# A change to a kernel

A Trainium2 kernel in Tile for eight cores. Each change is traced through the code before it is run; then its result is given, and at the end why.

## The inputs

From the reference program:

~~~python
kernel_name = 'mk_seq_preln_d1_jaxref_r8_70b0e6'
~~~

The reference program's inputs, by name, type and shape, before any split over the cores:

~~~text
L0_attn_x: bfloat16 [1, 1024, 256]
L0_attn_Wq: bfloat16 [256, 256]
L0_attn_bq: bfloat16 [256]
L0_attn_Wk: bfloat16 [256, 256]
L0_attn_bk: bfloat16 [256]
L0_attn_Wv: bfloat16 [256, 256]
L0_attn_bv: bfloat16 [256]
L0_attn_Wo: bfloat16 [256, 256]
L0_attn_bo: bfloat16 [256]
L0_ffn_gate_w: bfloat16 [256, 768]
L0_ffn_up_w: bfloat16 [256, 768]
L0_ffn_down_w: bfloat16 [768, 256]
L0_ffn_gate_scale: bfloat16 [768]
L0_ffn_up_scale: bfloat16 [768]
L0_ffn_down_scale: bfloat16 [256]
~~~

## The kernel

This version passes the check below.

~~~python
import numpy as np
import ml_dtypes
from contextlib import ExitStack
import concourse.bass as bass
from concourse import mybir
BF = mybir.dt.bfloat16
F32 = mybir.dt.float32
I16 = mybir.dt.int16
ALU = mybir.AluOpType
ACTF = mybir.ActivationFunctionType
G8 = [list(range(8))]
ALL8 = ("core_a", "core_b", "hbm")
NH, E, FI = 16, 256, 768
def input_shard_spec():
    return {"L0_attn_x": (None, ALL8, None)}
def _const_tables():
    hm = np.zeros((128, 8, 128), np.float32)
    for p in range(128):
        hm[p, p // 16] = 1.0
    d = np.arange(128) % 16
    theta = np.power(10000.0, -(d // 2 * 2).astype(np.float64) / 16.0).astype(np.float32)
    sign = np.where(d % 2 == 0, -1.0, 1.0)
    slot = np.arange(128)
    per = []
    for r in range(8):
        mask = (slot[:, None] <= 8 * np.arange(16)[None, :] + r).astype(np.float64)
        ang = ((128 * r + slot)[None, :].astype(np.float32) * theta[:, None]).astype(np.float64)
        per.append(np.concatenate([np.cos(ang), np.sin(ang) * sign[:, None], mask], axis=1))
    b = lambda a: a.astype(ml_dtypes.bfloat16)
    cen = (np.eye(256) - 1.0 / 256).reshape(2, 128, 256).transpose(1, 0, 2).reshape(128, 512)
    return b(np.concatenate([hm.reshape(128, 1024), cen], axis=1)), b(np.concatenate(per, axis=0))
def kernel(tc, ins, outs):
    nc = tc.nc
    out = outs[0]
    hm_np, tab_np = _const_tables()
    hm_d = nc.inline_tensor(hm_np, name="head_tab")
    tab_d = nc.inline_tensor(tab_np, name="core_tab")
    V, S, P, G, SP = nc.vector, nc.scalar, nc.tensor, nc.gpsimd, nc.sync
    with ExitStack() as st:
        sb = st.enter_context(tc.sbuf_pool(name="sb", bufs=1))
        ps = st.enter_context(tc.psum_pool(name="ps", bufs=1))
        T = lambda shape, dt, name: sb.tile(shape, dt, name=name)
        B = lambda bank, shape, dt, name, off=0: ps.tile(shape, dt, name=name, offset=2048 * bank + off)
        st.enter_context(tc.manual_schedule())
        x_sb = T([128, E], BF, "x_sb"); xq_sb = T([128, E], BF, "xq_sb")
        tab = T([128, 272], BF, "tab"); ident = T([128, 128], BF, "ident"); hmc = T([128, 1536], BF, "hmc")
        hmx = hmc[:, 0:1024].rearrange("p (h q) -> p h q", h=8)
        cen = hmc[:, 1024:1536].rearrange("p (t e) -> p t e", t=2)
        wk = T([128, 2, E], BF, "wk"); wq = T([128, 2, E], BF, "wq")
        wv = T([128, 2, E], BF, "wv"); wo = T([128, 2, E], BF, "wo")
        brow = T([128, 3, E], BF, "brow"); brs = T([128, 2, E], BF, "brs"); borow = T([1, E], BF, "borow"); dsrow = T([1, E], BF, "dsrow"); gsrow = T([1, 2, 128], BF, "gsrow")
        fw = T([128, 768], BF, "fw")
        wt = lambda n: ins[n][:, :].rearrange("(t p) e -> p t e", p=128)
        row = lambda n: ins[n][:].rearrange("(o f) -> o f", o=1)
        V.memset(brow[:], 0.0)
        SP.dma_start(out=x_sb[:], in_=ins["L0_attn_x"][0])
        S.dma_start(out=wq[:], in_=wt("L0_attn_Wq"))
        S.dma_start(out=wk[:], in_=wt("L0_attn_Wk"))
        for i, b in enumerate(("bq", "bk", "bv")):
            G.dma_start(out=brow[0:1, i, :], in_=row("L0_attn_" + b))
        pid = SP.partition_id()
        S.dma_start(out=wv[:], in_=wt("L0_attn_Wv"))
        SP.dma_start(out=tab[:], in_=tab_d[bass.ds(pid * 128, 128), :])
        SP.dma_start(out=hmc[:], in_=hm_d[:, :])
        ti = SP.snap(pid * 3 // 4)
        SP.dma_start(out=fw[:, 0:256].rearrange("p (k c) -> p k c", k=2), in_=wt("L0_ffn_gate_w").rearrange("p k (t c) -> t p k c", t=6)[bass.ds(ti, 1)].rearrange("o p k c -> (o p) k c"))
        SP.dma_start(out=fw[:, 256:512].rearrange("p (k c) -> p k c", k=2), in_=wt("L0_ffn_up_w").rearrange("p k (t c) -> t p k c", t=6)[bass.ds(ti, 1)].rearrange("o p k c -> (o p) k c"))
        SP.dma_start(out=fw[:, 512:768], in_=ins["L0_ffn_down_w"][bass.ds(ti * 128, 128), :])
        SP.dma_start(out=wo[:], in_=wt("L0_attn_Wo"))
        SP.dma_start(out=gsrow[:, 0, :], in_=row("L0_ffn_gate_scale")[:, bass.ds(ti * 128, 128)])
        SP.dma_start(out=gsrow[:, 1, :], in_=row("L0_ffn_up_scale")[:, bass.ds(ti * 128, 128)])
        SP.dma_start(out=dsrow[:], in_=row("L0_ffn_down_scale"))
        SP.dma_start(out=borow[:], in_=row("L0_attn_bo"))
        mask = tab[:, 256:272]
        dz = T([128, 512], BF, "dz"); V.memset(dz[:], 0.0)
        mhalf = T([128, 1], F32, "mhalf"); V.memset(mhalf[:], -0.5)
        dum = T([128, 1], F32, "dum")
        S.activation(dum[:], mhalf[:], ACTF.Exp)
        onef = T([128, 128], BF, "onef"); V.memset(onef[:], 1.0)
        ones = onef[0:1, :]
        G.affine_select(out=ident[:], in_=onef[:], compare_op=ALU.is_equal, fill=0.0, base=0, pattern=[[-1, 128]], channel_multiplier=1)
        vp = T([128, NH, 17], BF, "vp")
        V.memset(vp[:, :, 16:17], 1.0)
        Pt = [T([128, 8, 128], BF, "P%d" % R) for R in range(8)]
        V.memset(Pt[4][:, :, 0:64], 0.0)
        V.memset(brs[:], 0.0)
        for R in (1, 2):
            V.memset(Pt[R][:, :, 0:16 * R], 0.0)
        dmy = B(7, [128, 512], F32, "dmy")
        def spin(n, w=512, d=None):
            for _ in range(n):
                P.matmul((d or dmy)[:, 0:w], lhsT=dz[:, 0:128], rhs=dz[:, 0:w], start=True, stop=True)
        def ln_stats(src, nm):
            stt = T([128, 6], F32, nm + "s"); mv = T([128, 2], F32, nm + "mv")
            ve = T([128, 1], F32, nm + "ve"); rs = T([128, 1], F32, nm + "rs")
            V.bn_stats(stt[:], src)
            V.bn_aggr(mv[:], stt[:])
            V.tensor_scalar(ve[:], mv[:, 1:2], 1e-5, None, ALU.add)
            G.tensor_tensor(rs[:], ve[:], mhalf[:], ALU.pow)
            return mv, rs
        def ln_apply(dst, src, st_):
            V.tensor_scalar(dst, src, st_[0][:, 0:1], st_[1][:], ALU.subtract, ALU.mult)
        swp = lambda ap: ap.rearrange("p (i s) -> p i s", s=2)[:, :, ::-1]
        def w_transpose(p, w, t):
            for k in range(2):
                P.transpose(p[:, k, :], w[:, t, k * 128:(k + 1) * 128], ident[:])
        def bias_mm(p, bi, half):
            for s in range(2):
                P.matmul(p[:, s, :], lhsT=(brs if s else brow)[:, bi, half * 128:half * 128 + 128], rhs=onef[:], start=(s == 0), stop=False, skip_group_check=True)
        def proj(p, wT, half):
            for s in range(2):
                for k in range(2):
                    P.matmul(p[:, s, :], lhsT=wT[half][s][:, k, :], rhs=xnT[:, k, :], start=False, stop=(k == 1), skip_group_check=True)
        kg = [T([128, 8, 128], BF, "kg%d" % i) for i in range(2)]
        qg = [T([128, 128], BF, "qg%d" % i) for i in range(2)]
        vg = T([128, 8, NH * 17], BF, "vg")
        wgl = T([128, 8, 768], BF, "wgl")
        ccm = tc.collective(replica_groups=G8, shared_outs=[xq_sb[:], kg[0][:], qg[0][:], qg[1][:], kg[1][:], vg[:], wgl[:]], sems=7)
        cc = ccm.__enter__()
        sems = cc.sems
        waits = []
        def bcast(dst, src, **kw):
            i = len(waits)
            waits.append((sems[i], cc.remote_dma_broadcast_einops(dst, src, remote_sem=sems[i], **kw), dst))
        def acquire(*ids):
            for i in ids:
                cc.wait_inc(waits[i][0], waits[i][1], acquire=[waits[i][2]])
        wTs = {n: [[T([128, 2, 128], BF, "%sT%d%d" % (n, t, s)) for s in range(2)] for t in range(2)] for n in ("wq", "wk")}
        def evac_half(n, t, p):
            S.copy(wTs[n][t][0][:], p[:])
            S.copy(wTs[n][t][1][:].rearrange("p k (i s) -> p k i s", s=2), p[:].rearrange("p k (i s) -> p k i s", s=2)[:, :, :, ::-1])
        spin(5)
        stk = ln_stats(x_sb[:], "lnk")
        xn = T([128, E], BF, "xn"); xnT = T([128, 2, 128], BF, "xnT")
        ln_apply(xn[:], x_sb[:], stk)
        V.tensor_copy(brs[0:1].rearrange("p k (i s) -> p (k i) s", s=2), swp(brow[0:1, 0:2, :].rearrange("p k f -> p (k f)")))
        pwT = [B(i, [128, 2, 128], BF, "pw%d" % i) for i in range(4)]
        wl = (("wq", 0, wq), ("wk", 0, wk), ("wq", 1, wq), ("wk", 1, wk))
        def w_prep(i):
            n, t, w = wl[i]
            w_transpose(pwT[i], w, t)
            evac_half(n, t, pwT[i])
        w_prep(0)
        spin(1, 256)
        w_prep(1)
        w_prep(2)
        pq = [B(4, [128, 2, 128], F32, "pq0"), B(0, [128, 2, 128], F32, "pq1")]
        pk = [B(5, [128, 2, 128], F32, "pk0"), B(1, [128, 2, 128], F32, "pk1")]
        xp = B(6, [128, 2, 128], BF, "xp")
        for k in range(2):
            P.transpose(xp[:, k, :], xn[:, k * 128:(k + 1) * 128], ident[:])
        V.tensor_copy(xnT[:], xp[:])
        bcast(xq_sb[:], x_sb[:], rearrange="R (c S) f -> S (R c) f", sizes={"c": 16, "S": 8})
        for R in (3, 5):
            V.memset(Pt[R][:, :, 0:16 * R], 0.0)
        for R in (7, 6):
            G.memset(Pt[R][:, :, 0:16 * R], 0.0)
        w_prep(3)
        bias_mm(pq[0], 0, 0)
        bias_mm(pk[0], 1, 0)
        kT = [T([128, 128], BF, "kT%d" % i) for i in range(2)]
        qs = [T([128, 8, 16], BF, "qs%d" % i) for i in range(2)]
        t_ = {}
        def rmul(p, nm):
            t_[nm] = T([128, 2, 128], BF, "r" + nm)
            V.tensor_tensor(t_[nm][:], p[:], tab[:, 0:256].rearrange("p (s q) -> p s q", s=2), ALU.mult)
        def radd(dst, nm):
            r = (lambda ap: ap.rearrange("p (c s) -> p c s", s=8)) if nm[0] == "q" else (lambda ap: ap)
            V.tensor_tensor(dst, r(t_[nm][:, 0, :]), r(t_[nm][:, 1, :]), ALU.add)
        A2A = dict(rearrange="R p (S c) -> S p (R c)", sizes={"S": 8, "c": 16})
        qbd = [[T([128, 4, 128], BF, "qbd%d%d" % (i, g)) for g in range(2)] for i in range(2)]
        def expand(half):
            for hg in range(2):
                V.tensor_tensor(qbd[half][hg][:], qg[half][:].unsqueeze(1).broadcast_to([128, 4, 128]), hmx[:, 4 * hg:4 * hg + 4, :], ALU.mult)
        proj(pq[0], wTs["wq"], 0)
        rmul(pq[0], "q0")
        proj(pk[0], wTs["wk"], 0)
        rmul(pk[0], "k0")
        radd(qs[0][:].rearrange("p s c -> p c s"), "q0")
        radd(kT[0][:], "k0")
        bcast(qg[0][:], qs[0][:].rearrange("p s c -> p (s c)"), **A2A)
        bcast(kg[0][:], kT[0][:], repeat="R p f -> S p R f")
        wvT = T([128, 2, E], BF, "wvT"); woT = T([128, 2, E], BF, "woT"); woc = T([128, 2, E], BF, "woc")
        pwv = B(6, [128, 2, 2, 128], BF, "pwv")
        for t in range(2):
            w_transpose(pwv[:, t], wv, t)
        S.copy(wvT[:].rearrange("p k (t f) -> p t k f", t=2), pwv[:])
        bias_mm(pq[1], 0, 1)
        bias_mm(pk[1], 1, 1)
        proj(pq[1], wTs["wq"], 1)
        rmul(pq[1], "q1")
        proj(pk[1], wTs["wk"], 1)
        rmul(pk[1], "k1")
        pv = B(3, [128, E], F32, "pv")
        P.matmul(pv[:], lhsT=onef[:], rhs=brow[:, 2, :], start=True, stop=False)
        for k in range(2):
            P.matmul(pv[:], lhsT=xnT[:, k, :], rhs=wvT[:, k, :], start=False, stop=(k == 1))
        S.copy(vp[:, :, 0:16], pv[:].rearrange("p (h d) -> p h d", d=16))
        bcast(vg[:], vp[:].rearrange("p h d -> p (h d)"), repeat="R p f -> S p R f")
        acquire(1, 2)
        expand(0)
        radd(qs[1][:].rearrange("p s c -> p c s"), "q1")
        radd(kT[1][:], "k1")
        bcast(qg[1][:], qs[1][:].rearrange("p s c -> p (s c)"), **A2A)
        bcast(kg[1][:], kT[1][:], repeat="R p f -> S p R f")
        pwo = B(0, [128, 2, 2, 128], BF, "pwo"); pwc = B(1, [128, 2, E], F32, "pwc")
        for t in range(2):
            w_transpose(pwo[:, t], wo, t)
        for k in range(2):
            for t in range(2):
                P.matmul(pwc[:, k, :], lhsT=wo[:, t, k * 128:(k + 1) * 128], rhs=cen[:, t, :], start=(t == 0), stop=(t == 1))
        S.copy(woT[:].rearrange("p k (t f) -> p t k f", t=2), pwo[:])
        S.copy(woc[:], pwc[:])
        pgs = B(5, [128, 385], F32, "pgs")
        scl = T([128, 384], BF, "scl"); usb = T([128, 1], F32, "usb")
        P.matmul(pgs[:, 0:128], lhsT=ones, rhs=gsrow[:, 0, :], start=True, stop=True)
        P.matmul(pgs[:, 128:384], lhsT=ones, rhs=dsrow[:], start=True, stop=True)
        P.matmul(pgs[:, 384:385], lhsT=gsrow[:, 1, :], rhs=ones[:, 0:1], start=True, stop=True)
        V.tensor_copy(scl[:], pgs[:, 0:384])
        V.tensor_copy(usb[:], pgs[:, 384:385])
        acquire(0)
        px = B(7, [128, E], F32, "px")
        sx = T([128, 6], F32, "sx"); mx = T([128, 2], F32, "mx"); xbc = T([128, E], BF, "xbc")
        def x_bo(p):
            P.matmul(p, lhsT=ones, rhs=borow[:], start=True, stop=False)
            P.matmul(p, lhsT=ident[:], rhs=xq_sb[:], start=False, stop=True)
        x_bo(px[:])
        po = [B(6, [128, 8, 17], F32, "po0"), None]
        def po_zero(half):
            P.matmul(po[half][:].rearrange("p h d -> p (h d)"), lhsT=dz[:, 0:128], rhs=dz[:, 0:136], start=True, stop=True)
        fe = T([128, 768], BF, "fe"); fq = T([128, 768], BF, "fq")
        f2 = lambda t: t[:, 0:256].rearrange("p (k c) -> p k c", k=2)
        round_ops = [
            lambda: V.tensor_scalar(fe[:].bitcast(I16), fw[:].bitcast(I16), 0x7F80, None, ALU.bitwise_and),
            lambda: V.tensor_scalar(fe[:], fe[:], 2.0 ** -6, 24.0, ALU.max, ALU.mult),
            lambda: V.tensor_tensor(fw[:], fw[:], fe[:], ALU.add),
            lambda: V.tensor_tensor(fw[:], fw[:], fe[:], ALU.subtract),
            lambda: V.tensor_tensor(f2(fq), f2(fw), scl[:, 0:128].unsqueeze(1).broadcast_to([128, 2, 128]), ALU.mult),
            lambda: V.tensor_copy(fq[:, 256:512], fw[:, 256:512]),
            lambda: V.scalar_tensor_tensor(fq[:, 512:768], fw[:, 512:768], usb[:], scl[:, 128:384], ALU.mult, ALU.mult),
        ]
        chunks = [(0, c) for c in ((4,), (0,), (1, 7), (2, 6), (3, 5))] + [(1, c) for c in ((0,), (1, 7), (2, 6), (3, 5), (4,))]
        SLB = (4, 2, 0)
        sviews = {}
        def smm(c):
            half, Rs = chunks[c]
            one = Rs == (4,)
            Sp = B(SLB[c % 3], [128, 2, 256 if one else 512], F32, "S%d" % c)
            off = 0
            views = []
            for R in Rs:
                w = 128 - 16 * R
                for hg in range(2):
                    P.matmul(Sp[:, hg, off:off + 4 * w].rearrange("p (h q) -> p h q", h=4), lhsT=kg[half][:, R, :],
                             rhs=qbd[half][hg][:, :, 16 * R:], start=True, stop=True)
                views.append((R, Sp[:, :, off:off + 4 * w].rearrange("p g (h q) -> p g h q", h=4)))
                off += 4 * w
            sviews[c] = views
        def exps(c):
            for R, v in sviews[c]:
                S.activation(Pt[R][:, :, 16 * R:].rearrange("p (g h) q -> p g h q", g=2), v, ACTF.Exp, scale=0.25)
        def masks(c):
            for R, v in sviews[c]:
                dg = Pt[R][:, :, 16 * R:16 * R + 16]
                V.tensor_tensor(dg, dg, mask.unsqueeze(1).broadcast_to([128, 8, 16]), ALU.mult)
        def scores(c):
            smm(c); exps(c); masks(c)
        def pvs(c):
            half, Rs = chunks[c]
            for R in Rs:
                for h in range(8):
                    P.matmul(po[half][:, h, :], lhsT=Pt[R][:, h, :], rhs=vg[:, R, (half * 8 + h) * 17:(half * 8 + h + 1) * 17],
                             start=False, stop=True, skip_group_check=True)
        oT = T([128, 2, 128], BF, "oT")
        def normalise(half):
            rd = T([128, 8], F32, "rd%d" % half); on = T([128, 8, 16], BF, "on%d" % half)
            V.reciprocal(rd[:], po[half][:, :, 16])
            V.tensor_tensor(on[:], po[half][:, :, 0:16], rd[:].unsqueeze(2).broadcast_to([128, 8, 16]), ALU.mult)
            return on
        def o_transpose(half, on):
            P.transpose(op[half], on[:].rearrange("p h d -> p (h d)"), ident[:])
            V.tensor_copy(oT[:, half, :], op[half])
        scores(0)
        V.bn_stats(sx[:], px[:])
        V.bn_aggr(mx[:], sx[:])
        V.tensor_scalar(xbc[:], px[:], mx[:, 0:1], None, ALU.subtract)
        scores(1)
        po_zero(0)
        round_ops[0](); round_ops[1]()
        scores(2)
        acquire(4)
        expand(1)
        acquire(3)
        scores(3)
        pvs(0)
        round_ops[2]()
        acquire(5)
        scores(4)
        pvs(1)
        round_ops[3]()
        scores(5)
        pvs(2)
        for f in round_ops[4:]:
            f()
        po[1] = B(7, [128, 8, 17], F32, "po1")
        po_zero(1)
        bcast(wgl[:], fq[:], repeat="R p f -> S p R f")
        scores(6)
        pvs(3)
        acquire(6)
        ccm.__exit__(None, None, None)
        yg = T([128, 8, E], BF, "yg")
        cc2 = st.enter_context(tc.collective(replica_groups=G8, shared_outs=[yg[32 * a:32 * a + 32] for a in range(4)], sems=4))
        smm(7)
        exps(7)
        pvs(4)
        on0 = normalise(0)
        masks(7)
        smm(8)
        exps(8)
        t6 = B(6, [128, 512], F32, "t6")
        op = [t6[:, 256:320].bitcast(BF), None]
        pw = t6[:, 0:256]
        pvs(5)
        o_transpose(0, on0)
        masks(8)
        scores(9)
        pc = B(5, [128, 2, 128], F32, "pc")
        pvs(6)
        x_bo(pw)
        def x1c(lhs, rhs, first=False, last=False):
            for k in range(2):
                P.matmul(pc[:, k, :], lhsT=lhs[:, k * 128:k * 128 + 128], rhs=rhs, start=first and k == 0, stop=last, skip_group_check=True)
        x1c(xbc, ident[:], first=True)
        pvs(7)
        P.matmul(pw, lhsT=oT[:, 0, :], rhs=woT[:, 0, :], start=False, stop=True, skip_group_check=True)
        x1c(woc[:, 0], oT[:, 0, :])
        pvs(8)
        S.activation(dum[:], Pt[4][:, 0, 127:128], ACTF.Silu)
        pvs(9)
        dmy = B(1, [128, 512], F32, "dmy1")
        op[1] = B(4, [128, 128], BF, "op1")[:]
        spin(2, 512, dmy)
        on1 = normalise(1)
        o_transpose(1, on1)
        spin(1, 512, dmy)
        P.matmul(pw, lhsT=oT[:, 1, :], rhs=woT[:, 1, :], start=False, stop=True, skip_group_check=True)
        x1c(woc[:, 1], oT[:, 1, :], last=True)
        spin(1, 512, dmy)
        hT = T([128, 2, 128], BF, "hT")
        S.copy(hT[:], pc[:])
        rs2 = ln_stats(pw, "ln2")[1]
        wsl = (wgl[:, 0:3:2], wgl[:, 3:5], wgl[:, 6:7], wgl[:, 7:8])
        fbank, tbank = (2, 3, 0, 1), (4, 5, 7, 2)
        y = T([128, E], BF, "y")
        pgu = []
        for g, w in enumerate(wsl):
            n = w.shape[1]
            pgu.append(B(fbank[g], [128, 2, n, 128], F32, "pgu%d" % g))
            for u in range(2):
                for k in range(2):
                    P.matmul(pgu[g][:, u], lhsT=hT[:, k, :], rhs=w[:, :, u * 256 + k * 128:u * 256 + (k + 1) * 128], start=(k == 0), stop=(k == 1))
        sgs, pfs = [], []
        for g, w in enumerate(wsl):
            n = w.shape[1]
            sg = T([128, n, 128], F32, "sg%d" % g); f = T([128, n, 128], BF, "f%d" % g)
            S.activation(sg[:], pgu[g][:, 0], ACTF.Silu, scale=rs2[:])
            V.scalar_tensor_tensor(f[:], pgu[g][:, 1], rs2[:], sg[:], ALU.mult, ALU.mult)
            sgs.append(f)
        def f_transpose(g):
            n = wsl[g].shape[1]
            pf = B(tbank[g], [128, n, 128], BF, "pf%d" % g); fT = T([128, n, 128], BF, "fT%d" % g)
            for t in range(n):
                P.transpose(pf[:, t, :], sgs[g][:, t, :], ident[:])
            (S.copy if g < 3 else V.tensor_copy)(fT[:], pf[:])
            pfs.append(fT)
        def down(g):
            for t in range(wsl[g].shape[1]):
                P.matmul(pw, lhsT=pfs[g][:, t, :], rhs=wsl[g][:, t, 512:768], start=False, stop=True, skip_group_check=True)
        f_transpose(0)
        f_transpose(1)
        f_transpose(2)
        down(0)
        f_transpose(3)
        down(1)
        down(2)
        down(3)
        ys = [T([128, E], BF, "y%d" % a) for a in range(4)]
        i2 = []
        for a in range(4):
            rows = slice(32 * a, 32 * a + 32)
            (S.copy if a % 2 else V.tensor_copy)(ys[a][rows], pw[rows])
            i2.append(cc2.remote_dma_broadcast_einops(yg[rows], ys[a][rows, :], remote_sem=cc2.sems[a], repeat="R p f -> S p R f"))
        for a in range(4):
            rows = slice(32 * a, 32 * a + 32)
            cc2.wait_inc(cc2.sems[a], i2[a], acquire=[yg[rows]])
            SP.dma_start(out=out[0, 256 * a:256 * a + 256, :].rearrange("(j r) e -> j (r e)", r=8), in_=yg[rows].rearrange("p r e -> p (r e)"))
~~~

## The check

Each version is built for the chip and then run in the instruction-level simulator with its race detector on. The run must end, and the outputs must be finite and agree with the reference within bounds. A version can fail by a data race, a semaphore race, a deadlock, NaN or inf, wrong values, a read of memory that it has not written, or a refusal by the build. The simulator fills memory that was never written with NaN and refuses most reads of bytes that still belong to an earlier tile. Tile gives a tile its slot at its first write; tiles of one tag take their slots in the order in which the code first writes them, while other ready work may be reordered; a deadlock over slots is found when the kernel is built. The race detector takes semaphore waits and drains, with what follows from them, as order. Queue order serves between TensorE's matmuls and transposes, except in the row-tile case below; on another engine it does not order a compute instruction's write after an earlier compute instruction's read, whatever the distance. It also counts as data races, when nothing orders them, two engines on one PSUM bank and 32-partition quadrant, reads included; two matmuls from different row tiles of one tiling mode into one bank and quadrant; and two Pool instructions in which different Q7 cores both read or both write the same 16 partitions, the cores being counted from each operand's start partition. A wait on an engine's compute instruction covers its earlier compute instructions. Most reads of SBUF or PSUM bytes last written under another tensor's name are refused, padding included.

## Change 1, to the kernel above

~~~diff
--- before.py
+++ after.py
@@ -8,6 +8,7 @@
 I16 = mybir.dt.int16
 ALU = mybir.AluOpType
 ACTF = mybir.ActivationFunctionType
+NORM2_MAX = 240.0 ** 2
 G8 = [list(range(8))]
 ALL8 = ("core_a", "core_b", "hbm")
 NH, E, FI = 16, 256, 768
@@ -28,11 +29,13 @@
         per.append(np.concatenate([np.cos(ang), np.sin(ang) * sign[:, None], mask], axis=1))
     b = lambda a: a.astype(ml_dtypes.bfloat16)
     cen = (np.eye(256) - 1.0 / 256).reshape(2, 128, 256).transpose(1, 0, 2).reshape(128, 512)
-    return b(np.concatenate([hm.reshape(128, 1024), cen], axis=1)), b(np.concatenate(per, axis=0))
+    shm = np.where(np.arange(1031)[None, :] - 7 <= 8 * slot[:, None], 0.0, -1e30)
+    return b(shm), b(np.concatenate([hm.reshape(128, 1024), cen], axis=1)), b(np.concatenate(per, axis=0))
 def kernel(tc, ins, outs):
     nc = tc.nc
     out = outs[0]
-    hm_np, tab_np = _const_tables()
+    shm_np, hm_np, tab_np = _const_tables()
+    shm_d = nc.inline_tensor(shm_np, name="shifted_mask")
     hm_d = nc.inline_tensor(hm_np, name="head_tab")
     tab_d = nc.inline_tensor(tab_np, name="core_tab")
     V, S, P, G, SP = nc.vector, nc.scalar, nc.tensor, nc.gpsimd, nc.sync
@@ -72,6 +75,8 @@
         SP.dma_start(out=dsrow[:], in_=row("L0_ffn_down_scale"))
         SP.dma_start(out=borow[:], in_=row("L0_attn_bo"))
         mask = tab[:, 256:272]
+        negm = T([128, 1024], BF, "negm")
+        SP.dma_start(out=negm[:], in_=shm_d[:, bass.ds(7 - pid, 1024)])
         dz = T([128, 512], BF, "dz"); V.memset(dz[:], 0.0)
         mhalf = T([128, 1], F32, "mhalf"); V.memset(mhalf[:], -0.5)
         dum = T([128, 1], F32, "dum")
@@ -115,7 +120,8 @@
         qg = [T([128, 128], BF, "qg%d" % i) for i in range(2)]
         vg = T([128, 8, NH * 17], BF, "vg")
         wgl = T([128, 8, 768], BF, "wgl")
-        ccm = tc.collective(replica_groups=G8, shared_outs=[xq_sb[:], kg[0][:], qg[0][:], qg[1][:], kg[1][:], vg[:], wgl[:]], sems=7)
+        ng = T([128, 8, 32], BF, "ng")
+        ccm = tc.collective(replica_groups=G8, shared_outs=[xq_sb[:], kg[0][:], qg[0][:], qg[1][:], kg[1][:], vg[:], ng[:], wgl[:]], sems=8)
         cc = ccm.__enter__()
         sems = cc.sems
         waits = []
@@ -203,6 +209,9 @@
         radd(kT[1][:], "k1")
         bcast(qg[1][:], qs[1][:].rearrange("p s c -> p (s c)"), **A2A)
         bcast(kg[1][:], kT[1][:], repeat="R p f -> S p R f")
+        nrm = T([128, 32], BF, "nrm"); sq = [T([128, 128], BF, "sq%d" % i) for i in range(4)]
+        for i, v in enumerate((kT[0][:], kT[1][:], qs[0][:].rearrange("p s c -> p (s c)"), qs[1][:].rearrange("p s c -> p (s c)"))):
+            G.tensor_tensor(sq[i][:], v, v, ALU.mult)
         pwo = B(0, [128, 2, 2, 128], BF, "pwo"); pwc = B(1, [128, 2, E], F32, "pwc")
         for t in range(2):
             w_transpose(pwo[:, t], wo, t)
@@ -234,9 +243,10 @@
             lambda: V.tensor_scalar(fe[:].bitcast(I16), fw[:].bitcast(I16), 0x7F80, None, ALU.bitwise_and),
             lambda: V.tensor_scalar(fe[:], fe[:], 2.0 ** -6, 24.0, ALU.max, ALU.mult),
             lambda: V.tensor_tensor(fw[:], fw[:], fe[:], ALU.add),
-            lambda: V.tensor_tensor(fw[:], fw[:], fe[:], ALU.subtract),
+            lambda: (G.tensor_tensor(fw[:, 0:256], fw[:, 0:256], fe[:, 0:256], ALU.subtract),
+                     G.tensor_tensor(fw[:, 512:768], fw[:, 512:768], fe[:, 512:768], ALU.subtract),
+                     G.tensor_tensor(fq[:, 256:512], fw[:, 256:512], fe[:, 256:512], ALU.subtract)),
             lambda: V.tensor_tensor(f2(fq), f2(fw), scl[:, 0:128].unsqueeze(1).broadcast_to([128, 2, 128]), ALU.mult),
-            lambda: V.tensor_copy(fq[:, 256:512], fw[:, 256:512]),
             lambda: V.scalar_tensor_tensor(fq[:, 512:768], fw[:, 512:768], usb[:], scl[:, 128:384], ALU.mult, ALU.mult),
         ]
         chunks = [(0, c) for c in ((4,), (0,), (1, 7), (2, 6), (3, 5))] + [(1, c) for c in ((0,), (1, 7), (2, 6), (3, 5), (4,))]
@@ -272,6 +282,40 @@
                     P.matmul(po[half][:, h, :], lhsT=Pt[R][:, h, :], rhs=vg[:, R, (half * 8 + h) * 17:(half * 8 + h + 1) * 17],
                              start=False, stop=True, skip_group_check=True)
         oT = T([128, 2, 128], BF, "oT")
+        def safe_attention():
+            sm = T([128, 1024], F32, "sm"); pb = T([128, 1024], BF, "pb"); pbT = T([128, 8, 128], BF, "pbT")
+            rm = T([128, 1], F32, "rm"); nb = T([128, 1], F32, "nb")
+            for half in range(2):
+                pof = B(3, [128, 8, 17], F32, "pof%d" % half)
+                P.matmul(pof[:].rearrange("p h d -> p (h d)"), lhsT=dz[:, 0:128], rhs=dz[:, 0:136], start=True, stop=True)
+                for h in range(8):
+                    Sf = B(0, [128, 1024], F32, "Sf%d%d" % (half, h))
+                    for b in range(2):
+                        P.matmul(Sf[:, 512 * b:512 * b + 512], lhsT=qbd[half][h // 4][:, h % 4, :],
+                                 rhs=kg[half][:, 4 * b:4 * b + 4, :].rearrange("p r k -> p (r k)"), start=True, stop=True)
+                    for b in range(2):
+                        V.tensor_tensor(sm[:, 512 * b:512 * b + 512], Sf[:, 512 * b:512 * b + 512], negm[:, 512 * b:512 * b + 512], ALU.add)
+                    V.tensor_reduce(rm[:], sm[:], mybir.AxisListType.X, ALU.max)
+                    V.tensor_scalar(nb[:], rm[:], -0.25, None, ALU.mult)
+                    S.activation(pb[:], sm[:], ACTF.Exp, bias=nb[:], scale=0.25)
+                    ptf = B(2, [128, 8, 128], BF, "ptf%d%d" % (half, h))
+                    for R in range(8):
+                        P.transpose(ptf[:, R, :], pb[:, 128 * R:128 * R + 128], ident[:])
+                    V.tensor_copy(pbT[:], ptf[:])
+                    for R in range(8):
+                        P.matmul(pof[:, h, :], lhsT=pbT[:, R, :], rhs=vg[:, R, (half * 8 + h) * 17:(half * 8 + h + 1) * 17],
+                                 start=False, stop=True, skip_group_check=True)
+                rd = T([128, 8], F32, "rdf%d" % half); on = T([128, 8, 16], BF, "onf%d" % half)
+                V.reciprocal(rd[:], pof[:, :, 16])
+                V.tensor_tensor(on[:], pof[:, :, 0:16], rd[:].unsqueeze(2).broadcast_to([128, 8, 16]), ALU.mult)
+                opf = B(4, [128, 128], BF, "opf%d" % half)
+                P.transpose(opf[:], on[:].rearrange("p h d -> p (h d)"), ident[:])
+                V.tensor_copy(oT[:, half, :], opf[:])
+            x_bo(pw)
+            x1c(xbc, ident[:], first=True)
+            for half in range(2):
+                P.matmul(pw, lhsT=oT[:, half, :], rhs=woT[:, half, :], start=False, stop=True, skip_group_check=True)
+                x1c(woc[:, half], oT[:, half, :], last=half == 1)
         def normalise(half):
             rd = T([128, 8], F32, "rd%d" % half); on = T([128, 8, 16], BF, "on%d" % half)
             V.reciprocal(rd[:], po[half][:, :, 16])
@@ -286,6 +330,11 @@
         V.tensor_scalar(xbc[:], px[:], mx[:, 0:1], None, ALU.subtract)
         scores(1)
         po_zero(0)
+        pn = B(7, [128, 32], F32, "pn")
+        for i in range(4):
+            P.matmul(pn[:, 8 * i:8 * i + 8], lhsT=sq[i][:], rhs=hmx[:, :, 0], start=True, stop=True)
+        V.tensor_copy(nrm[:], pn[:])
+        bcast(ng[:], nrm[:], repeat="R p f -> S p R f")
         round_ops[0](); round_ops[1]()
         scores(2)
         acquire(4)
@@ -308,6 +357,19 @@
         scores(6)
         pvs(3)
         acquire(6)
+        nm = T([128, 32], BF, "nm"); nmx = T([16, 2], F32, "nmx"); okf = T([16, 1], BF, "okf"); thr = T([16, 1], F32, "thr")
+        flag = T([1, 1], mybir.dt.int32, "flag")
+        V.memset(thr[:], NORM2_MAX)
+        V.tensor_reduce(nm[:], ng[:].rearrange("p r c -> p c r"), mybir.AxisListType.X, ALU.max)
+        ptn = B(2, [16, 2, 128], BF, "ptn")
+        for i in range(2):
+            P.transpose(ptn[:, i, :], nm[:, 16 * i:16 * i + 16], ident[:])
+        V.tensor_reduce(nmx[:], ptn[:], mybir.AxisListType.X, ALU.max)
+        V.scalar_tensor_tensor(okf[:], nmx[:, 0:1], nmx[:, 1:2], thr[:], ALU.mult, ALU.is_le)
+        pfl = B(2, [1, 1], F32, "pfl")
+        P.matmul(pfl[:], lhsT=okf[:], rhs=onef[0:16, 0:1], start=True, stop=True)
+        V.tensor_copy(flag[:], pfl[:])
+        acquire(7)
         ccm.__exit__(None, None, None)
         yg = T([128, 8, E], BF, "yg")
         cc2 = st.enter_context(tc.collective(replica_groups=G8, shared_outs=[yg[32 * a:32 * a + 32] for a in range(4)], sems=4))
@@ -338,6 +400,7 @@
         pvs(8)
         S.activation(dum[:], Pt[4][:, 0, 127:128], ACTF.Silu)
         pvs(9)
+        fl = nc.values_load(flag[:], engines=[mybir.EngineType.PE, mybir.EngineType.Activation, mybir.EngineType.DVE], min_val=0, max_val=16)
         dmy = B(1, [128, 512], F32, "dmy1")
         op[1] = B(4, [128, 128], BF, "op1")[:]
         spin(2, 512, dmy)
@@ -346,6 +409,8 @@
         spin(1, 512, dmy)
         P.matmul(pw, lhsT=oT[:, 1, :], rhs=woT[:, 1, :], start=False, stop=True, skip_group_check=True)
         x1c(woc[:, 1], oT[:, 1, :], last=True)
+        with tc.If(fl < 16, preferred_fallthrough_block=False):
+            safe_attention()
         spin(1, 512, dmy)
         hT = T([128, 2, 128], BF, "hT")
         S.copy(hT[:], pc[:])
~~~

### Trace

1. The hunks in order.
   - `NORM2_MAX` = 57600.
   - `_const_tables` returns a third table `shm`, [128, 1031].
   - `kernel` registers it as `shm_d`.
   - `negm` [128, 1024] is loaded by SP at column `7 - pid`.
   - `ng` [128, 8, 32] joins `shared_outs`; `sems` goes from 7 to 8.
   - Pool forms four squares `sq[i]`; `nrm` is declared.
   - `round_ops[3]` becomes three Pool subtracts and the old copy entry goes.
   - `safe_attention` uses PSUM banks 0-1 (`Sf`), 2 (`ptf`), 3 (`pof`), 4 (`opf`), plus `pw` and `pc`.
   - `pn` in bank 7 feeds `nrm` and a broadcast.
   - After `acquire(6)` a flag is computed with `ptn` and `pfl` in bank 2; `acquire(7)` follows.
   - `values_load` loads `fl` on PE, Activation and DVE.
   - A `tc.If(fl < 16)` block holds `safe_attention()`.

2. Mask table. At core r, column j holds table column j + 7 - r, so the test is j - r <= 8*slot. `A2A` with `"p (c s) -> p c s"`, s=8, puts token 128R + 8c + r of the sequence at query slot 16R + c, which is 8*slot + r. Keys in `kg` are 128R + k. The mask is the causal condition. For r=0 the last column is 7 + 1023 = 1030, inside 1031; for r=7 the first is 0. The index is in bounds.

3. Does the new broadcast shift the wait indices? `bcast` calls in code order: 0 `xq_sb`, 1 `qg[0]`, 2 `kg[0]`, 3 `vg`, 4 `qg[1]`, 5 `kg[1]`, 6 `ng`, 7 `wgl`. `acquire(4)`, `(3)` and `(5)` keep their meaning. `acquire(6)` now precedes the read of `ng`, and `acquire(7)` precedes `ccm.__exit__` and every use of `wgl`. Eight increments meet eight semaphores; each semaphore has one waiter.

4. Squares. `G.tensor_tensor(sq[i][:], v, v, ALU.mult)` reads `kT` and `qs`, written by the `radd` calls above it, all in SBUF, so Pool touches no PSUM. All operands start at partition 0, so each Q7 core stays on its own partitions. The broadcasts only read the same sources. Legal.

5. `pn`. `hmx[:, :, 0]` is [128, 8], the head indicator; `sq[i]` is [128 features, 128 tokens]; the result is [128, 8] at columns 8i. Bank 7 held `px`, whose last read is the `xbc` subtraction, placed before `pn`. `po[1]`, also bank 7, is first written after `V.tensor_copy(nrm[:], pn[:])`. Each of the three tiles is finished before the next begins.

6. Round operations. The list now has six entries; `round_ops[4:]` is the gate multiply and the down multiply. `round_ops[3]` writes `fw[:, 0:256]`, `fw[:, 512:768]` in place and `fq[:, 256:512]` = fw - fe, the value the removed copy delivered. Each output column of `fq` is still written once before `bcast(wgl[:], fq[:], ...)`.

7. Flag. `nm` is the per-column maximum over the eight cores, columns 0-15 for keys and 16-31 for queries. `ptn` is [16, 2, 128] BF, the transposes' input dtype. `nmx` is [16, 2]; `okf` is 1 where the product is at most 57600; `pfl` sums 16 ones to 16. `flag` is int32, written from fp32. `pfl` takes bank 2 after `nmx` has read `ptn`, and `smm(7)` takes banks 2-3 after `flag` has read `pfl`. Chunk 4's tile in banks 2-3 was read by `exps(4)` earlier. The sequence closes. A bf16 output of a maximum is not a sum, so a low-precision accumulation check has no evident target there.

8. Operands of `safe_attention`. `V.tensor_tensor(sm, Sf, negm, ALU.add)` has one PSUM input, which the Trainium skill's PSUM page allows for VectorE. Each score matmul writes 512 fp32, one bank. `ptf` is 8*128*2 = 2048 bytes, one bank. `x_bo(pw)` and `x1c(..., first=True)` restart both accumulators. `oT` is fully rewritten before use.

9. Bank occupancy when the If is reached. `pw` is in bank 6 and `pc` in bank 5; both must live on and are not overlapped. Bank 4: `op1` was last read by `o_transpose(1, on1)`, so `opf` finds it finished. Banks 2-3 held chunk 7, read by `exps(7)`, so `ptf` and `pof` find them finished. Banks 0-1: `Sf` is `B(0, [128, 1024], F32, ...)`, 4096 bytes, bytes 0-4095 of PSUM. Chunk 8 there was read by `exps(8)`.

10. Is anything else living in bank 1? `dmy = B(1, [128, 512], F32, "dmy1")` covers bytes 2048-4095. It is first written by `spin(2, 512, dmy)` before `on1`, and again by the `spin(1, 512, dmy)` before the last `pw` update ahead of the If. The change places the If next, and directly after it stands `spin(1, 512, dmy)`, another write to the same `dmy1` tile. So `dmy1` is live on both sides of the If, and `Sf00` is first written inside it at overlapping bytes.

11. Can `Sf00` get its place? A tile takes its slot at its first write, and the earlier tile's slot is freed by a release that depends on all its accessors. `dmy1`'s last accessor is the spin after the If. Therefore the first `Sf00` matmul waits for a release that depends on an instruction behind it. The If is scheduled as one unit, and `manual_schedule` keeps the written order, so the later spin cannot be moved in front of the block. `Sf00` waits for `dmy1`, `dmy1` waits for the spin, and the spin stands behind `Sf00`.

12. Does an untaken branch avoid it? With modest norms `fl` is 16 and the body is skipped at run time, so its wrong or right values may not matter. The slot cycle is settled while building, where both paths exist, so skipping gives no escape. Could explicit offsets exempt overlapping tiles from release? In the earlier code every reuse of a bank comes after the older tile's last use: `dmy` in bank 7 before `px`, `pgs` before `pc`, `po0` before `t6`. None shows an older tile used again after a newer overlapping one, so the printed lines offer no such exemption.

13. Weighing. The broadcasts, flag arithmetic, mask, rounding and other banks trace through. The one conflict is `Sf` across banks 0-1 with `dmy1` live over the If. It does not depend on data or on a schedule, and it is met at build time as a slot deadlock. Some doubt remains over how strictly fixed-offset tiles wait for release. The forecast is that the build finds a deadlock.

Verdict before the run: it deadlocks (chance of passing: 30 in 100).

### Result

The version deadlocked.

~~~text
concourse.bass_interp.DeadlockException: Deadlock detected!
Tile Sf00_638 (needed by I-630, BassTileConditionalBlock from kernel.py::412) is waiting for a slot of tag 'offset=0 bytes=4096 bufs=1 align_bytes=32' of pool 'ps' (bufs=1); live tiles on the bytes of that tag's free slots: dmy1_616.
If tiles on the same bytes must be live at the same time, give one of them other bytes, for example with offset= or a larger ring window.
Core 0, ins I-1080, InstMatmult from kernel.py::97 deadlocked waiting for instruction I-630, BassTileConditionalBlock from kernel.py::412 to start in instruction I-1080
Core 0, ins I-1082, InstTensorCopy from kernel.py::416 deadlocked waiting for instruction I-1078, InstMatmult from kernel.py::395 to complete in instruction I-1082
Core 0, ins I-1082, InstTensorCopy from kernel.py::416 deadlocked waiting for instruction I-1079, InstMatmult from kernel.py::395 to complete in instruction I-1082
Core 0, ins I-1082, InstTensorCopy from kernel.py::416 deadlocked waiting for instruction I-630, BassTileConditionalBlock from kernel.py::412 to start in instruction I-1082
Core 0, ins I-1087, InstBNStats from kernel.py::101 deadlocked waiting for instruction I-1077, InstMatmult from kernel.py::317 to complete in instruction I-1087
Core 0, ins I-1087, InstBNStats from kernel.py::101 deadlocked waiting for instruction I-630, BassTileConditionalBlock from kernel.py::412 to start in instruction I-1087
Core 0, ins I-1088, InstBNStatsAggregate from kernel.py::102 deadlocked waiting for instruction I-1087, InstBNStats from kernel.py::101 to complete in instruction I-1088
Core 0, ins I-1089, InstTensorScalarPtr from kernel.py::103 deadlocked waiting for instruction I-1088, InstBNStatsAggregate from kernel.py::102 to complete in instruction I-1089
Core 0, ins I-1090, InstTensorTensor from kernel.py::104 deadlocked waiting for instruction I-1089, InstTensorScalarPtr from kernel.py::103 to complete in instruction I-1090
[cut]
~~~

## Trying a fix

Steps 10 and 11 found it: the conditional block I-630 needs Sf00_638 at offset 0 for 4096 bytes, while dmy1_616 holds bytes 2048-4095 until the spin after the block. That spin needs a new bank 1 tile, so dmy1 ends before the block.

~~~diff
--- before.py
+++ after.py
@@ -412,4 +412,5 @@
         with tc.If(fl < 16, preferred_fallthrough_block=False):
             safe_attention()
+        dmy = B(1, [128, 512], F32, "dmy2")
         spin(1, 512, dmy)
         hT = T([128, 2, 128], BF, "hT")
~~~

dmy1 now ends with the spin before the last pw update ahead of the block, so Sf00 can take banks 0-1. dmy2 is first written after the block, once the last Sf tile is done, and ends before pgu3 takes bank 1. No bank is added. The remaining risk is a fault the build had not reached, in the body of the conditional, its join or the flag's load. The traced values and the other banks look sound, so a pass is likely. Chance of passing: 84 in 100.

The patched version passed the check.

The run confirms that one tile per side of the block removes the slot deadlock and that the rest passes this check; the printed result does not show whether the inputs took the branch, and the patched version was not run on a chip. The patch cures the fault and gives up no part of the change. The code also suggests moving `Sf` to banks 2-3, `ptf` to bank 0 and `pof` to bank 7, all past their last uses there. No run tested that.

## Why change 1 failed

In Tile, a tile takes its slot at its first write and is released only after its last accessor, and a conditional block is scheduled as one unit. A tile used on both sides of the block therefore keeps its bytes throughout, if its later use cannot be moved in front of the block. Here `manual_schedule` also holds the trailing spin behind the block, as the message for I-1080 shows, so neither can go first.

The trailing spin also stands in the passing kernel; there no tile on bank 1 is first written between the spins on `dmy1`.

On a chip. The build stops while the instructions are being ordered, so no program exists and nothing reaches a chip.

The trace in hindsight. The forecast before the first run was right. Steps 10 and 11 decided it, and both hold.

Step 7's statement about chunk 4 holds on a recount: with `SLB = (4, 2, 0)`, chunks 1, 4 and 7 sit in banks 2-3, chunk 5 in banks 0-1 and chunk 6 in banks 4-5, so chunk 4 is the last score tile there before `ptn`.

The result settles step 12's doubt about explicit offsets and step 13's about fixed-offset tiles: they do wait for release. Step 7's "no evident target" was a guess; the patched version passed with that line unchanged.

To carry over. When a conditional block is inserted into a Tile kernel with PSUM tiles at fixed offsets, check that no tile used both before and after the block overlaps the bytes of a tile first written inside it. Under `manual_schedule` the same holds without a block, for any tile first written between two uses of an earlier tile on its bytes, where the later use stands behind that first write on the same engine.
